# A change to a kernel

A Trainium2 kernel in raw Bass. Each change is traced through the code before it is run; then its result is given, and at the end why.

## The inputs

From the reference program:

~~~python
kernel_name = 'mk_xattn_ffn_d2_seqx_r4_22eaa5'
~~~

The reference program's inputs, by name, type and shape:

~~~text
x: float32 [4, 1024, 256]
ctx_1024: float32 [4, 77, 256]
mask_1x1xSxS2_fk1: float32 [1, 1, 1024, 77]
mask_Bx1xSxS2_bk1: bool [4, 1, 1024, 77]
L0_xattn_wq_w: float32 [256, 256]
L0_xattn_wq_b: float32 [256]
L0_xattn_wk_w: float32 [256, 256]
L0_xattn_wk_b: float32 [256]
L0_xattn_wv_w: float32 [256, 256]
L0_xattn_wv_b: float32 [256]
L0_xattn_wo_w: float32 [256, 256]
L0_xattn_wo_b: float32 [256]
L0_ffn_router: float32 [256, 8]
L0_ffn_experts_gate: float32 [8, 256, 128]
L0_ffn_experts_up: float32 [8, 256, 128]
L0_ffn_experts_down: float32 [8, 128, 256]
L0_ffn_shared_gate: float32 [256, 256]
L0_ffn_shared_up: float32 [256, 256]
L0_ffn_shared_down: float32 [256, 256]
L1_xattn_Wq: float32 [256, 256]
L1_xattn_bq: float32 [256]
L1_xattn_Wk: float32 [256, 256]
L1_xattn_bk: float32 [256]
L1_xattn_Wv: float32 [256, 256]
L1_xattn_bv: float32 [256]
L1_xattn_Wo: float32 [256, 256]
L1_xattn_bo: float32 [256]
L1_ffn_ln1_g: float32 [256]
L1_ffn_ln1_b: float32 [256]
L1_ffn_w1: float32 [1024, 256]
L1_ffn_b1: float32 [1024]
L1_ffn_ln2_g: float32 [1024]
L1_ffn_ln2_b: float32 [1024]
L1_ffn_w2: float32 [256, 1024]
L1_ffn_b2: float32 [256]
~~~

## The kernel

This version passes the check below. Parts that the changes do not touch are left out, as marked.

~~~python
from contextlib import ExitStack
import numpy as np
import concourse.bass as bass
from concourse import mybir
F32 = mybir.dt.float32
F32R = mybir.dt.float32r
BF16 = mybir.dt.bfloat16
U8 = mybir.dt.uint8
ALU = mybir.AluOpType
ACT = mybir.ActivationFunctionType
AX = mybir.AxisListType
P = 128
B, SQ, D = 4, 1024, 256
# ... lines 14 to 17 left out
T = B * SQ // P
# ... lines 19 to 56 left out
def count(eng, sem, n):
    if n > 0:
        eng.wait_ge(sem, n)
# ... lines 60 to 84 left out
def factors(dve, sb, tiles, v, y, n, s_y, s_f, to=("rs", "nm")):
# ... lines 86 to 126 left out
def diagonal(pool, sb, t, done):
    pool.tensor_scalar(sb["dg"][t % 2][:], sb["ident"][:], sb["sa"][:, 2, t:t + 1], 1.0, ALU.mult,
# ... lines 129 to 151 left out
def keys_phase(nc, dram, sb):
    with ExitStack() as ctx:
# ... lines 154 to 164 left out
        pst = lambda n, s: ctx.enter_context(nc.psum_tensor(n + sb["tag"], s, F32))
# ... lines 166 to 189 left out
        def _(pool):
# ... lines 191 to 193 left out
            pool.memset(sb["ident"][:], 0.0).then_inc(s_c, 1)
# ... lines 195 to 215 left out
            pool.affine_select(out=sb["ident"][:], in_=sb["ident"][:], compare_op=ALU.not_equal, fill=1.0,
# ... lines 217 to 230 left out
        def _(act):
# ... lines 232 to 239 left out
            for b in range(B):
# ... lines 241 to 243 left out
                act.activation(rep[b % 2][:, :, 0:HG * SK].rearrange("p g (a n) -> p g a n", n=SK),
                               c.broadcast_to([P, G, HG, SK]), ACT.Copy)
                act.activation(rep[b % 2][:, :, HG * SK:CK * P], sb["ctx"][:, :, 0:CK * P - HG * SK],
                               ACT.Copy).then_inc(s_rep, 1)
# ... lines 248 to 274 left out
            dve.wait_ge(sb["x_in"][0], 16)
            for t in range(TB):
                last = dve.bn_stats(st[:, t, :], sb["x"][:, t, :])
            last.then_inc(s_bn, 1)
            values(2)
            dve.wait_ge(s_bn, 1)
            for t in range(TB):
                last = dve.bn_aggr(sb["mv"][:, t, :], st[:, t, :])
            last.then_inc(s_bn, 1)
            dve.wait_ge(s_bn, 2)
            variance(dve, sb, first, vr[:], s_var)
            values(3)
            factors(dve, sb, first, vr[:], yr[:], 0, s_y, s_f)
        @block.tensor
        def _(pe):
            pe.wait_ge(s_bvb, 1)
            for k in range(G):
                mm = pe.matmul(po[:, 0:D], bvb[:, k, :], aw[:, k, 3 * D:4 * D], start=(k == 0), stop=(k == G - 1))
            mm.then_inc(s_bo, 1)
            for g in range(G):
                for k in range(G):
                    mm = pe.matmul(pk[:, g, 0:B * SK], aw[:, k, D + g * P:D + (g + 1) * P], sb["ctx"][:, k, :],
                                   start=(k == 0), stop=(k == G - 1))
                mm.then_inc(s_kt, 1)
            for b in range(B):
                pe.wait_ge(s_rep, b + 1)
                if b >= 2:
                    pe.wait_ge(s_vb, b - 1)
                for c in range(CK):
                    h = first_pair(c) * QH
                    for k in range(G):
                        wv = aw[:, k, 2 * D:3 * D].rearrange("p (g w) -> p g w", g=G)[:, :, h:h + P // 2]
                        mm = pe.matmul(pv[:, b % 2, c * P:(c + 1) * P], rep[b % 2][:, k, c * P:(c + 1) * P],
                                       wv, start=(k == 0), stop=(k == G - 1))
                mm.then_inc(s_v, 1)
def weight_piece(sb, low, n):
    if n < CH:
        return sb["W"][:, n, low * G * D:(low + 1) * G * D].rearrange("p (k d) -> p k d", d=D)
    c = 2 * (n - CH)
    return sb["W"][:, c:c + 2, 2 * G * D + low * D:2 * G * D + (low + 1) * D]
def raw_part(sb, n):
    return sb["rep"][n // 2][:, (n % 2) * PIECE:(n % 2 + 1) * PIECE].rearrange("p (k d) -> p k d", d=D)
def raw_piece(dram, n):
    if n < CH:
        return dram["gu"][:, n * D:(n + 1) * D].rearrange("(k p) d -> p k d", p=P)
    c = 2 * (n - CH)
    return dram["dn"][c * P:(c + 2) * P, :].rearrange("(c p) d -> p c d", p=P)
def attention_phase(nc, dram, sb, layer):
    tag = sb["tag"]
    spent, sb["spent"] = sb["spent"] if layer else [], [] if layer else sb["spent"]
    with ExitStack() as ctx:
        sem = lambda n: taken(ctx, nc, sb, n + tag)
        sbt = lambda n, s, d=F32: ctx.enter_context(nc.sbuf_tensor(n + tag, s, d))
        pst = lambda n, s, d=F32: ctx.enter_context(nc.psum_tensor(n + tag, s, d))
        (early_st, early_mv, factor_step, powers_ok, gathered, padded, logged, refined, normed, xt_ps, xt_sb, q_ps, q_sb, scored, masked, maxed, shifted, exped, pt_ps, pt_sb,
         weighed, recips, o_norm, projected, biased, added, stated) = (sem(n) for n in (
             "early_st", "early_mv", "factor_step", "powers_ok", "gathered", "padded", "logged", "refined", "normed", "xt_ps", "xt_sb", "q_ps", "q_sb", "scored", "masked", "maxed", "shifted",
             "exped", "pt_ps", "pt_sb", "weighed", "recips", "o_norm", "projected", "biased", "added", "stated"))
        if layer == 1:
            (x_normed, x_step, x_biased, rows_ok, x_max, x_unit, x_inverse, x_round, x_diag) = (sem(n) for n in (
                "x_normed", "x_step", "x_biased", "rows_ok", "x_max", "x_unit", "x_inverse", "x_round", "x_diag"))
            first_joined = sem("first_joined")
        NS = HG * SK
        QS = HQ * SK
        chunks = [(g, c) for g in range(G) for c in range(CK)]
        J = -(-len(chunks) // 4)
        pair = lambda n, s: [sbt(f"{n}{i}", s) for i in range(2)]
        turned = sb["sx"][1][:].rearrange("p j d -> p (j d)")
        xn, xt = ([turned[:, (2 * n + i) * D:(2 * n + i + 1) * D] for i in range(2)] for n in range(2))
        q, ot, rc = (pair(n, [P, D]) for n in ("q", "ot", "rc"))
        sm = pair("sm", [P, G, NS])
        mx = pair("mx", [P, G, HG])
        pr = pair("pr", [P, G, CK * P])
        if layer == 0:
            spare = sb["V1"][:].rearrange("p b g c w -> p (b g c w)").rearrange("p (u n w) -> p u n w", u=2, w=P)
            pt = [spare[:, i, :, :] for i in range(2)]
        else:
            pt = [buffer[:].rearrange("p (n w) -> p n w", w=P) for buffer in sb["rep"]]
        st = pair("st", [P, 6])
        pA = pst("pA", [P, 512])
# ... lines 355 to 360 stand in the diff
                "first_step", "abs_sums", "abs_total", "quant_step", "clipped", "y_in"))
            s_scaled = sem("scaled")
            rowsum, wsc, wabs = sbt("w_rowsum", [P, 4]), sbt("w_scale", [P, 2]), sbt("w_abs", [P, 2])
            halves = [slice(i * HID, (i + 1) * HID) for i in range(2)]
            yb = [sb["ha"][:, a * TB:(a + 1) * TB, :] for a in range(TOPK)]
            raw = [sb[n][:].rearrange("p k n -> p (k n)") for n in ("w1", "w2")]
            rounded = [sb[n][:].rearrange("p k n -> p (k n)") for n in ("q1", "q2")]
            ABS, TOTAL, ROWS = (4, 5, 6, 7), 8, (9, 10, 12, 13, 14, 15)
            SCALES, CLIPS, ROUNDS = (24, 25, 28, 29), (26, 27, 30, 31), (27, 28, 31, 32)
            UNITS, ROUND_X, JOINS = (24, 25, 26, 27), (28, 29), (-1, 1, 3, 5)
        block = ctx.enter_context(nc.Block())
        aw, bqkv, bo = sb["aw"][layer], sb["bqkv"][layer], sb["bo"][layer]
        X, K, V, sel, MV = sb["x"], sb["K"], sb["V"], sb["sel"], sb["mv"]
        batch = lambda b: slice(b * TB, (b + 1) * TB)
        four = lambda n: slice(n * ST, (n + 1) * ST)
        own_norm, mlp_norm = ("rs", "nm"), ("rs_x", "nm_x")
        if layer == 0:
            turns = [(batch(b), -1 if b == 1 else TB * (b - 1), own_norm) for b in range(1, B)]
        else:
            turns = [(slice(AHEAD, ST), -3, own_norm), (slice(ST, TB), -1, own_norm)]
            turns += [(four(n), ST * n - 5, own_norm) for n in range(TB // ST, T // ST)]
            turns += [(four(n), ST * n + 5, mlp_norm) for n in range(T // ST - 1)]
            turns.sort(key=lambda turn: turn[1])
        turned_by = lambda t, to: max([n + 1 for n, (of, _, what) in enumerate(turns) if what == to and of.start <= t],
                                      default=0)
        FIRST = turns[0][0].start
        def normed_at(t):
            return [t - TB - 2] if 0 <= t - TB - 2 < XT else []
        vr = [sbt(f"var{b}", [P, TB]) for b in range(len(turns))]
        powers = sbt("powers", [P, TB])
        early = sbt("early", [P, T, 6])
        def ahead(t):
            if layer == 0:
                n, many = (TB + 2 * (t + 4), 2) if t < 0 else (2 * TB + t, 1)
                return [n + i for i in range(many) if n + i < T]
            if t in (-3, -1):
                return list(range(AHEAD, ST) if t == -3 else range(ST, TB))
            return [TB + t] if 0 <= t < T - TB else []
        of_chunks = lambda j: range(4 * j, min(4 * j + 4, len(chunks)))
        rounds = [[(h + r, h) for h in range(PAIRS)] for r in range(2)]
        @block.sync
        def _(sp):
            if layer == 0:
                rows = lambda ap: ap.rearrange("(k p) n -> p k n", p=P)
                sp.dma_start(sb["rt"][:], rows(dram["rt"])).then_inc(sb["moe_in"], 16)
                sp.dma_start(sb["aw"][1][:], rows(dram["aw"][1])).then_inc(sb["att_in"][1], 16)
                sp.dma_start(sb["m1"][:], rows(dram["m1"])).then_inc(sb["att_in"][1], 16)
                sp.wait_ge(sb["zeros_ok"], 1)
                blocks = NE * REGION // GW // ZEROINGS
                for n in range(max(ZEROINGS, PIECES)):
                    if n < PIECES:
                        if n >= RAW:
                            sp.wait_ge(sb["split_low"], n - RAW + 1)
                        sp.dma_start(raw_part(sb, n % RAW), raw_piece(dram, n)).then_inc(sb["raw_in"][n % RAW], 16)
                    if n < ZEROINGS:
                        sp.wait_ge(added, n + 1)
                        sp.dma_start(dram["slots"][n * blocks * GW:(n + 1) * blocks * GW, :]
                                     .rearrange("(n p j) d -> p n (j d)", p=P, j=ST),
                                     sb["sx"][0][:].rearrange("p (a j) d -> p a (j d)", a=1).broadcast_to([P, blocks, ST * ROW])
                                     ).then_inc(sb["zeroed"], 16)
                sp.wait_ge(sb["zeroed"], 16 * ZEROINGS)
            else:
                rows = lambda ap: ap.rearrange("(k p) n -> p k n", p=P)
                for a in range(TOPK):
                    sp.dma_start(yb[a], mixed_rows(dram, a, TB, TB)).then_inc(y_in, 16)
                for name in ("w1", "w2"):
                    sp.dma_start(sb[name][:], rows(dram[name])).then_inc(sb["w_in"], 16)
                for name in MLP_ROWS:
                    sp.dma_start(sb[name][:], dram[name].broadcast_to(list(sb[name].shape))).then_inc(sb["mlp_in"], 16)
        @block.gpsimd
        def _(pool):
            clear_spent(pool, spent)
            for u in range(2):
                pool.memset(pr[u][:, :, NS:CK * P], 0.0).then_inc(padded, 1)
            pool.memset(powers[:], -0.5).then_inc(powers_ok, 1)
            def shift(t, u, g):
                pool.wait_ge(maxed, G * t + g + 1)
                heads = sm[u][:, g, :].rearrange("p (h k) -> p h k", k=SK)
                pool.tensor_tensor(heads, heads,
                                   mx[u][:, g, :].rearrange("p (h a) -> p h a", a=1).broadcast_to([P, HG, SK]),
# ... lines 441 to 465 left out
                if a == 0:
                    pool.wait_ge(sb["y_in"][2], 16 * TOPK)
                else:
                    pool.wait_ge(first_joined, ST - AHEAD + 1 + a)
                pool.tensor_tensor(of, of, sb["rep"][a][:, 0:ST * D], ALU.add).then_inc(first_joined, 1)
            def rows_of(t):
                if t == ROWS[0]:
                    pool.wait_ge(sb["mlp_in"], 16 * len(MLP_ROWS))
                    pool.wait_ge(s_q, 2)
                    pool.tensor_scalar(sb["clip"][:], sb["wsi"][:], 1e-5, None, ALU.mult).then_inc(rows_ok, 1)
                for n, name in enumerate(("g1", "c1")):
                    if t == ROWS[n]:
                        pool.tensor_scalar(sb[name][:], sb[name][:], sb["wsi"][:, 0:1], None, ALU.mult).then_inc(rows_ok, 1)
                for n in range(4):
                    if t == ROWS[2 + n]:
                        row = sb[("g2", "c2")[n // 2]][:, n % 2 * 512:(n % 2 + 1) * 512]
                        pool.tensor_scalar(row, row, sb["wsi"][:, 1:2], None, ALU.mult).then_inc(rows_ok, 1)
            def between(t):
                if t in JOINS:
                    join(JOINS.index(t), 0)
                rows_of(t)
                for n in normed_at(t - 1):
                    pool.wait_ge(x_normed, n + 1)
                    offset_x(pool, sb, n, x_biased)
                if t in ROUND_X:
                    pool.wait_ge(x_inverse, 1)
                    for n in range(2):
                        round_x(pool, sb, 2 * ROUND_X.index(t) + n, x_round)
            def behind(t):
                if t in JOINS:
                    join(JOINS.index(t), 1)
                for b, a, when in ((2, 0, 0), (2, 1, 2), (3, 0, 4), (3, 1, 6)):
                    if t == when:
                        fetch(pool, dram, sb, b, a)
                for n in normed_at(t - 1):
                    if n == 0:
                        pool.wait_ge(rows_ok, 3)
                    pool.wait_ge(x_normed, n + 1)
                    scale_x(pool, sb, n, x_step)
                    shift_x(pool, sb, n, 2 * n + 1, x_step)
                if t == T:
                    for n in range(READY):
                        diagonal(pool, sb, n, x_diag)
            def open_norms(t):
                for n, (of, turn, to) in enumerate(turns):
                    if t == turn:
                        if to == own_norm:
                            pool.wait_ge(early_mv, of.stop - FIRST)
                        else:
                            pool.wait_ge(gathered, of.stop)
                        open_norm(pool, sb, of, vr[n][:, 0:of.stop - of.start], factor_step, to)
            def close_norms(t):
                for n, (of, turn, to) in enumerate(turns):
                    if t == turn + 1:
                        if n == 0:
                            pool.wait_ge(powers_ok, 1)
                        wide = of.stop - of.start
                        close_norm(pool, sb, of, vr[n][:, 0:wide], powers[:, 0:wide], n, factor_step, to)
            def step(t, u, has):
                if has(1):
                    shift(t + 1, 1 - u, 0)
                close_norms(t)
                if layer == 1:
                    between(t)
                if has(1):
                    shift(t + 1, 1 - u, 1)
                    bias(t + 1)
                if layer == 1:
                    behind(t)
                if layer == 1 and t == -3:
                    second_pair()
                    second_half(0)
                if layer == 1 and t == -2:
                    second_half(1)
                if layer == 0 and 0 <= t - SPLIT_FROM < PIECES:
                    residue(t - SPLIT_FROM)
                open_norms(t)
            lay_out_steps(step, 3, 1)
        @block.tensor
        def _(pe):
# ... lines 546 to 554 stand in the diff
                count(pe, q_sb, t)
                for g in range(G):
                    for k in range(G):
                        mm = pe.matmul(pA[:, D + g * P:D + (g + 1) * P], aw[:, k, g * P:(g + 1) * P],
                                       xt[u][:, k * P:(k + 1) * P], start=(k == 0), stop=(k == G - 1),
                                       skip_group_check=True)
                mm.then_inc(q_ps, 1)
            def scores(t, u):
                pe.wait_ge(q_sb, t + 1)
                count(pe, masked, G * t)
                for g in range(G):
                    for r in range(ROWS_OF_HEADS):
                        own = slice(r * QH, (r + 1) * QH)
                        mm = pe.matmul(pS[:, r, g * QS:(g + 1) * QS], q[u][own, g * P:(g + 1) * P],
                                       K[own, t // TB, g, :], start=True, stop=True, skip_group_check=True)
                mm.then_inc(scored, 1)
            def turn_p(t, u, j):
                if j == 0:
                    if t == 0:
                        pe.wait_ge(padded, 2)
# ... lines 575 to 580 stand in the diff
                    mm = pe.transpose(pT[:, (J * t + j) % 2, (n % 4) * P:(n % 4 + 1) * P],
                                      pr[u][:, g, c * P:(c + 1) * P], sb["ident"][:])
                mm.then_inc(pt_ps, 1)
            def weigh(t, u):
                count(pe, added, t)
                for g in range(G):
                    pe.wait_ge(pt_sb, J * t + g + 2)
                    for r in range(2):
                        for what in range(2):
                            for c, h in rounds[r]:
                                own = slice(h * QH, (h + 1) * QH)
                                of = slice((h - first_pair(c)) * QH, (h - first_pair(c) + 1) * QH)
                                left = sel[:, c, of] if what else V[:, t // TB, g, c, of]
                                at = what * D + g * P
                                mm = pe.matmul(pO[own, at:at + P], left, pt[u][:, g * CK + c, :],
                                               start=(g == 0 and r == 0 and what == 0), stop=(r == 1),
                                               skip_group_check=True)
                mm.then_inc(weighed, 1)
            def project(t, u):
                pe.wait_ge(o_norm, t + 1)
                for k in range(G):
                    mm = pe.matmul(pO[:, 0:D], ot[u][:, k * P:(k + 1) * P], aw[:, k, 3 * D:4 * D],
                                   start=(k == 0), stop=(k == G - 1), skip_group_check=True)
                mm.then_inc(projected, 1)
            def total():
                pe.wait_ge(s_abs, len(ABS))
                pe.matmul(pA[:, 0:4], sb["ones"][:], rowsum[:], start=True, stop=True).then_inc(s_tot, 1)
                pe.wait_ge(s_q, 1)
            def step(t, u, has):
                if has(0):
                    turn_p(t, u, 0)
# ... lines 612 to 617 stand in the diff
                    project(t - 1, 1 - u)
# ... lines 619 to 626 stand in the diff
                    weigh(t, u)
            lay_out_steps(step, 4, 1)
        @block.scalar
        def _(act):
            if layer == 0:
                act.preload_act_table_set("natural_log_exp_and_others")
            def norm(t, u):
                count(act, factor_step, 4 * turned_by(t, own_norm))
                count(act, xt_ps, t - 1)
                act.activation(xn[u], X[:, t, :], ACT.Identity, scale=sb["rs"][:, t:t + 1],
                               bias=sb["nm"][:, t:t + 1]).then_inc(normed, 1)
# ... lines 638 to 644 stand in the diff
                    count(act, pt_ps, J * (t - 1))
                act.activation(pr[u][:, g, 0:NS], sm[u][:, g, :], ACT.Exp).then_inc(exped, 1)
            def pt_out(t, u, j):
                if j == 0:
                    count(act, weighed, t - 1)
                act.wait_ge(pt_ps, J * t + j + 1)
                if layer == 1 and t == 0 and j == 0:
                    act.wait_ge(first_joined, ST - AHEAD + 1 + TOPK)
                lo, n = 4 * j, len(of_chunks(j))
                act.activation(pt[u][:, lo:lo + n, :].rearrange("p n t -> p (n t)"),
                               pT[:, (J * t + j) % 2, 0:n * P], ACT.Copy).then_inc(pt_sb, 1)
            def inverse(t, u):
                act.wait_ge(weighed, t + 1)
                act.activation(rc[u][:], pO[:, D:2 * D], ACT.Ln).then_inc(logged, 1)
                act.wait_ge(logged, t + 1)
                act.activation(rc[u][:], rc[u][:], ACT.Exp, scale=-1.0).then_inc(recips, 1)
            def round_weights(n):
                act.wait_ge(sb["raw_in"][n % RAW], 16 * (n // RAW + 1))
                act.activation(weight_piece(sb, 0, n), raw_part(sb, n % RAW), ACT.Copy).then_inc(sb["split_high"], 1)
            def step(t, u, has):
                if has(-1):
                    inverse(t - 1, 1 - u)
                if layer == 0 and 0 <= t - SPLIT_FROM < PIECES:
                    round_weights(t - SPLIT_FROM)
                if has(0):
                    pt_out(t, u, 0)
                    pt_out(t, u, 1)
                    pt_out(t, u, 2)
                if has(1):
                    exp(t + 1, 1 - u, 0)
                if has(3):
                    xt_out(t + 3, 1 - u)
                if has(1):
                    exp(t + 1, 1 - u, 1)
                if has(4):
                    norm(t + 4, u)
            def with_weights(t, u, has):
                step(t, u, has)
                if layer == 1:
                    for n in normed_at(t):
                        if n == 0:
                            act.wait_ge(joined, ST * TOPK)
                        act.wait_ge(factor_step, 4 * turned_by(n, mlp_norm))
                        norm_x(act, sb, n, x_normed)
                    if t in ABS:
                        n, half = ABS.index(t) // 2, halves[ABS.index(t) % 2]
                        act.wait_ge(sb["w_in"], 2 * 16)
                        act.activation(rounded[n][:, half], raw[n][:, half], ACT.Abs,
                                       accum_out=rowsum[:, ABS.index(t):ABS.index(t) + 1]).then_inc(s_abs, 1)
                    if t in ROUNDS:
                        n, half = ROUNDS.index(t) // 2, halves[ROUNDS.index(t) % 2]
                        act.wait_ge(s_clip, ROUNDS.index(t) + 1)
                        act.wait_ge(s_abs, len(ABS))
                        act.activation(rounded[n][:, half], raw[n][:, half], ACT.Copy, bias=-MAGIC)
            lay_out_steps(with_weights, 4, 1)
        @block.vector
        def _(dve):
            def mask(t, u, g):
                dve.wait_ge(scored, t + 1)
                count(dve, exped, G * (t - 2) + g + 1)
                if layer == 1 and t % TB == 0 and g == 0:
                    dve.wait_ge(s_m, 2 * (t // TB) + 2)
                every = sb["mask"][:, t if layer else t % TB, :].rearrange("p (a b k) -> p a b k", a=1, b=1)
                dve.tensor_tensor(sm[u][:, g, :].rearrange("p (b h k) -> p b h k", b=ROWS_OF_HEADS, k=SK),
                                  pS[:, :, g * QS:(g + 1) * QS].rearrange("p b (h k) -> p b h k", k=SK),
                                  every.broadcast_to([P, ROWS_OF_HEADS, HQ, SK]),
                                  ALU.min if layer else ALU.add).then_inc(masked, 1)
            def largest(t, u, g):
                dve.wait_ge(masked, G * t + g + 1)
                dve.tensor_reduce(mx[u][:, g, :], sm[u][:, g, :].rearrange("p (h k) -> p h k", k=SK),
                                  AX.X, ALU.max).then_inc(maxed, 1)
            def q_out(t, u):
                dve.wait_ge(q_ps, t + 1)
                count(dve, scored, t - 1)
                dve.tensor_tensor(q[u][:].rearrange("p (g n) -> p g n", g=G),
                                  pA[:, D:2 * D].rearrange("p (g n) -> p g n", g=G),
                                  bqkv[:, 0, :].rearrange("p (g a) -> p g a", a=1).broadcast_to([P, G, P]),
                                  ALU.add).then_inc(q_sb, 1)
            def refine(t, u):
                dve.wait_ge(recips, t + 1)
# ... lines 725 to 728 left out
            def normalise(t, u):
                count(dve, projected, t - 1)
# ... lines 731 to 763 left out
            def scales():
                dve.wait_ge(s_tot, 1)
                dve.tensor_reduce(wabs[:], pA[:, 0:4].rearrange("p (n h) -> p n h", h=2), AX.X, ALU.add).then_inc(s_q, 1)
# ... lines 767 to 828 left out
def moe_phase(nc, dram, sb):
    tag = sb["tag"]
    spent, sb["spent"] = sb["spent"], []
    with ExitStack() as ctx:
        sem = lambda n: taken(ctx, nc, sb, n + tag)
        sbt = lambda n, s, d=F32: ctx.enter_context(nc.sbuf_tensor(n + tag, s, d))
        pst = lambda n, s, d=F32: ctx.enter_context(nc.psum_tensor(n + tag, s, d))
# ... lines 836 to 960 left out
        def _(pe):
# ... lines 962 to 964 left out
            def turn(g, u, j, opening=False):
# ... lines 966 to 970 left out
                for k in range(G):
                    mm = pe.transpose(to[:, k * P:(k + 1) * P], rows[u][:, j, k * P:(k + 1) * P], sb["ident"][:])
# ... lines 973 to 979 left out
            def route_back(g):
                pe.wait_ge(l_sb, g + 1)
                for j in range(ST):
                    mm = pe.transpose(pL[:, j * P:(j + 1) * P], lg[:, j * P:(j + 1) * P], sb["ident"][:])
# ... lines 984 to 1054 left out
            def quad_turn(q, h, u):
                pe.wait_ge(loaded[u], 16 * (h + 1))
                pe.wait_ge(q_low, 2 * q + 1)
                for k in range(G):
                    for j in range(ST):
                        mm = pe.transpose(bX[k][:, j * P:(j + 1) * P], sx[u][:, j, k * P:(k + 1) * P], sb["ident"][:])
# ... lines 1061 to 1116 left out
        def _(act):
# ... lines 1118 to 1125 left out
            def x_high(g, u, j, opening=False):
                act.wait_ge(xt_ps, ST * g + j + 1)
                of = first_bank[j] if opening else pX[:, 0:D]
                act.activation(xh[u][:, :, j * P:(j + 1) * P], of.rearrange("p (k n) -> p k n", k=G),
                               ACT.Copy).then_inc(xh_ok, 1)
            def logits_out(g):
                act.wait_ge(l_ps, g + 1)
                act.activation(lg[:], pL[:], ACT.Copy).then_inc(l_sb, 1)
            def replicate(b):
                c = sb["ctx"][:, :, b * SK:(b + 1) * SK].rearrange("p g (a n) -> p g a n", a=1)
                act.activation(copies[b].rearrange("p g (a n) -> p g a n", n=SK), c.broadcast_to([P, G, TURNS, SK]),
                               ACT.Copy).then_inc(s_rep, 1)
# ... lines 1138 to 1144 left out
            def high(s, c):
# ... lines 1146 to 1148 left out
                act.activation(hh[c][:], hf[c][:], ACT.Copy).then_inc(hh_ok, 1)
# ... lines 1150 to 1180 left out
            def quad_high(q, u, k):
                act.wait_ge(q_turned, 2 * q + k + 1)
                act.activation(xh[u][:, k, :], bX[k][:], ACT.Copy).then_inc(q_high, 1)
            weights_at = {}
            def gate_up_weights(q, u):
                at = weights_at[q] = act.value_load(tab_w[0:1, q:q + 1], min_val=0, max_val=(NE - 1) * WC)
                act.wait_ge(q_gated, q + 1)
                act.activation(wb[u][:, 0:2 * G * D], flat_w[:, bass.ds(at, 2 * G * D)], ACT.Copy).then_inc(q_wg, 1)
            def down_weights(q, u):
                at = weights_at.pop(q)
                act.wait_ge(q_down, q + 1)
                act.activation(wb[u][:, 2 * G * D:WC], flat_w[:, bass.ds(at + 2 * G * D, 2 * D)], ACT.Copy).then_inc(q_wd, 1)
# ... lines 1193 to 1195 left out
            def quad_hh(q, u):
                act.wait_ge(q_mixed, q + 3)
                act.wait_ge(q_down, q + 1)
                act.activation(hh[u][:], hf[u][:], ACT.Copy).then_inc(q_hh, 1)
# ... lines 1200 to 1452 left out
def mlp_phase(nc, dram, sb):
    with ExitStack() as ctx:
        sem = lambda n: ctx.enter_context(nc.semaphore(n + "_m"))
        sbt = lambda n, s, d=F32: ctx.enter_context(nc.sbuf_tensor(n + "_m", s, d))
        pst = lambda n, s, d=F32: ctx.enter_context(nc.psum_tensor(n + "_m", s, d))
# ... lines 1458 to 1478 left out
        pA = pst("pA", [P, 2, D])
# ... lines 1480 to 1532 left out
        def _(pe):
            def turn_x(p):
                count(pe, qx_ok, 2 * p + 2 - QUAD)
                count(pe, qat_sb, p)
                for n in range(2):
                    for k in range(G):
                        mm = pe.transpose(pA[:, n, k * P:(k + 1) * P], ha[:, 2 * p + n, k * P:(k + 1) * P], sb["ident"][:])
                mm.then_inc(qat_ps, 1)
            def offset(t, u):
                count(pe, diag_ok, t + 1 - READY)
                count(pe, gelu_ok, t - 1)
# ... lines 1544 to 1554 left out
            def turn_h(t, u):
                pe.wait_ge(qh_ok, t + 1)
                count(pe, qct_sb, t)
                for k in range(KH):
                    mm = pe.transpose(pC[:, k * P:(k + 1) * P], hn[u][:, k * P:(k + 1) * P], sb["ident"][:])
                mm.then_inc(qct_ps, 1)
            def down(t, u):
                pe.wait_ge(qct_sb, t + 1)
                count(pe, y_ok, t)
# ... lines 1564 to 1566 left out
            def step(t, u, has):
# ... lines 1568 to 1571 left out
                if has(5):
                    if (t + 5) % 2 == 0:
                        turn_x((t + 5) // 2)
# ... lines 1575 to 1579 left out
        def _(act):
            act.preload_act_table_set("gelu_and_others")
            def x_turned(p):
                act.wait_ge(qat_ps, p + 1)
                count(act, up_ps, 2 * (p - 1))
                act.activation(qat[p % 2][:].rearrange("p n k q -> p (n k q)"), pA[:].rearrange("p n d -> p (n d)"),
                               ACT.Copy, bias=-MAGIC).then_inc(qat_sb, 1)
            def h_rounded(t, u):
                act.wait_ge(hs_ok, t + 1)
                act.activation(hn[u][:], hn[u][:], ACT.Copy, bias=MAGIC, scale=col(sc[u], 2)).then_inc(qh_ok, 1)
            def squares(t, u):
                act.wait_ge(mean_ok, t + 1)
                count(act, squared, t)
                act.activation(sq[:], ge[u][:], ACT.Square, bias=col(se[u], 1),
                               accum_out=col(se[u], 2)).then_inc(squared, 1)
            def h_turned(t, u):
                act.wait_ge(qct_ps, t + 1)
                count(act, down_ps, t - 1)
                act.activation(qct[u][:].rearrange("p k n -> p (k n)"), pC[:], ACT.Copy, bias=-MAGIC).then_inc(qct_sb, 1)
            def gelu(t, u):
                act.wait_ge(up_ps, t + 1)
                count(act, squared, t - 1)
                count(act, centred, t - 1)
# ... lines 1603 to 1622 left out
        def _(dve):
# ... lines 1624 to 1626 left out
            def centre(t, u):
                dve.wait_ge(mean_ok, t + 1)
                count(dve, qct_ps, t - 1)
# ... lines 1630 to 1654 left out
            def units(t):
# ... lines 1656 to 1658 left out
                if phase < 2:
                    first = q * QUAD + 2 * phase
                    count(dve, x_step, 2 * (first + 2 - XT))
# ... lines 1662 to 1683 left out
def build(nc, dram):
    with ExitStack() as ctx:
        sb = {"spent": []}
# ... lines 1687 to 1694 left out
        keep("ident", [P, P])
# ... lines 1696 to 1796 left out
~~~

## The check

Each version is built for the chip and then run in the instruction-level simulator with its race detector on. The run must end, and the outputs must be finite and agree with the reference within bounds. A version can fail by a data race, a semaphore race, a deadlock, NaN or inf, wrong values, a read of memory that it has not written, or a refusal by the build. The simulator fills memory that was never written with NaN and refuses most reads of bytes that still belong to an earlier tile.

## Change 1, to the kernel above

~~~diff
--- before.py
+++ after.py
@@ -355,6 +355,7 @@
         pO = pst("pO", [P, 512])
         pS = pst("pS", [P, 4, 512])
         pT = pst("pT", [P, 2, 512])
+        spare_half = lambda t: pT[:, (J * (t - 3) + J - 1) % 2, D:2 * D]
         joined = sem("joined")
         if layer == 1:
             s_m, s_abs, s_tot, s_q, s_clip, y_in = (sem(n) for n in (
@@ -546,9 +547,9 @@
             def turn_x(t, u):
                 pe.wait_ge(normed, t + 1)
                 count(pe, xt_sb, t)
-                count(pe, q_sb, t)
+                count(pe, pt_sb, J * (t - 3) + J - 2)
                 for k in range(G):
-                    mm = pe.transpose(pA[:, k * P:(k + 1) * P], xn[u][:, k * P:(k + 1) * P], sb["ident"][:])
+                    mm = pe.transpose(spare_half(t)[:, k * P:(k + 1) * P], xn[u][:, k * P:(k + 1) * P], sb["ident"][:])
                 mm.then_inc(xt_ps, 1)
             def queries(t, u):
                 pe.wait_ge(xt_sb, t + 1)
@@ -575,6 +576,7 @@
                     pe.wait_ge(exped, G * t + 1)
                 if j == 1:
                     pe.wait_ge(exped, G * t + 2)
+                    pe.wait_ge(xt_sb, min(t + 3, T))
                 count(pe, pt_sb, J * t + j - 1)
                 for n in of_chunks(j):
                     g, c = chunks[n]
@@ -612,6 +614,8 @@
                     turn_p(t, u, 1)
                 if has(2):
                     queries(t + 2, u)
+                if has(3):
+                    turn_x(t + 3, 1 - u)
                 if has(0):
                     turn_p(t, u, 2)
                 if has(-1):
@@ -619,8 +623,6 @@
                 if layer == 1 and t == TOTAL:
                     pe.wait_ge(q_sb, t + 3)
                     total()
-                if has(3):
-                    turn_x(t + 3, 1 - u)
                 if has(2):
                     scores(t + 2, u)
                 if has(0):
@@ -638,7 +640,7 @@
             def xt_out(t, u):
                 act.wait_ge(xt_ps, t + 1)
                 count(act, q_ps, t - 1)
-                act.activation(xt[u], pA[:, 0:D], ACT.Copy).then_inc(xt_sb, 1)
+                act.activation(xt[u], spare_half(t), ACT.Copy).then_inc(xt_sb, 1)
             def exp(t, u, g):
                 act.wait_ge(shifted, G * t + g + 1)
                 if g == 0:
~~~

### Trace

1. The hunks, in order.
   - A new name `spare_half(t)` is columns D:2D (256:512) of `pT` slot `(J*(t-3)+J-1)%2`.
   - `turn_x` drops its `q_sb` wait, gains `pt_sb >= J*(t-3)+J-2`, and writes `spare_half(t)` instead of `pA[:, 0:D]`.
   - `turn_p` with j=1 gains `xt_sb >= min(t+3, T)`.
   - PE `step` calls `turn_x(t+3)` between `queries(t+2)` and `turn_p(t,2)`, and no longer after `total()`.
   - `xt_out` reads `spare_half(t)`.

2. Sizes. D=256 and P=128, so G=2. `weigh` waits for `pt_sb` at J*t+3 with g=1, and `pt_out` runs for j=0,1,2, so J=3. CK's own line is left out. `wv` takes P//2 columns for a chunk and `rounds` uses chunks h and h+1 for each head row. With four `pS` rows (QH=32, PAIRS=4), CK=5. That gives 10 chunks: j=0 and j=1 hold four each, j=2 holds two. So `turn_p(t,2)` writes columns 0:256, and `pt_out` with n=2 reads the same columns. The half 256:512 is free for that turn.

3. Slots. At PE step s, `turn_x(s+3)` uses (3s+2)%2, the slot of `turn_p(s,2)`. At s=0 both use slot 0, at s=1 slot 1, at s=28 slot 0. One slot is 512 fp32, one 2 KiB bank. The prologue tiles 0, 1, 2 use slots 1, 0, 1.

4. Is the slot free when `turn_x(s+3)` writes? Its previous full user is `turn_p(s,0)`, read by `pt_out(s,0)`, the increment number 3s+1 of `pt_sb`. The new wait is 3(s+3-3)+1 = 3s+1, which matches. For tiles 0..2 it is -8, -5, -2, and `count` skips it. There `count(pe, xt_sb, t)` protects: tile 2 waits for 2, beyond the read of tile 0 from slot 1.

5. Can ACT read one half while PE writes the other? The Trainium skill's PSUM page makes disjoint columns of one bank × quadrant collide too. `turn_p(s,2)` follows `turn_x(s+3)` into this bank, and `xt_ps` has already been incremented. ACT, however, issues `pt_out(s,2)` before `xt_out(s+3)`, and `pt_out(s,2)` waits for `pt_ps >= 3s+3`. ACT's queue is strict FIFO, so the read of the spare half starts after the last transpose of `turn_p(s,2)` is complete. Closed by `act.wait_ge(pt_ps, J * t + j + 1)`.

6. Next writers. `turn_p(s+1,0)` uses the other bank. `turn_p(s+1,1)` uses (3s+4)%2, the spare half's bank, and waits for `xt_sb >= s+4`, exactly `xt_out(s+3)`. Its `pt_sb >= 3s+3` covers `pt_out(s,2)`. `turn_x(s+4)` goes to the other bank. First trip: `turn_p(0,0)` writes slot 0, last read by `xt_out(1)`; PE had already waited for `xt_sb >= 2` in `turn_x(2)`. `turn_p(0,1)` writes slot 1 after `xt_sb >= 3`. With T=32, `turn_p(29,1)` waits for 32 and `turn_p(31,1)` also for 32, which is the full count.

7. Do the transposes damage each other's values? A transpose may clear has_written bits of the bank, but not data. Nothing accumulates in `pT`, so both halves keep their numbers.

8. Does the earlier position deadlock? `turn_x(s+3)` needs `normed >= s+4`, issued at the end of ACT step s-1. ACT work there needs PE step s-1 or earlier: `pt_out(s-1,2)` and, for `norm`, `xt_ps >= s+2`. The printed pool order puts `close_norms(s-1)` before `shift(s,1)`, and `turn_p(s,1)` already needs the exp behind that shift. Tile 8 in layer 1, for example, is closed at pool step 4 and needed at PE step 5. `turn_p(s,1)` needs `xt_out(s+2)` from ACT step s-1, fed by `turn_x(s+2)` in PE step s-1 and `q_ps >= s+1` from PE step s-2. No cycle.

9. Was the dropped `q_sb` wait carrying anything else? `queries` keeps its own `count(pe, q_sb, t)` before writing `pA`. `total()` at t=TOTAL=8 waits for `q_sb >= 11`, so the DVE read of `pA` is over before `pA[:, 0:4]` is written, and `s_q` holds PE until the sum has been read. ACT now has no read of `pA`. `xt` reuse stays held by `q_ps >= t-1`, and `xn` reuse by `xt_ps >= t-1`.

10. Operands: fp32 transposes into PSUM and an ACT read of 256 contiguous fp32 values are legal. J and `pT` exist before use. No space is added.

11. Forecast: nothing found fails. The riskiest access is `xt_out(s+3)` reading a bank that `turn_p(s,2)` also writes. It is closed before by `pt_out(s,2)`'s `pt_ps` wait and after by `pe.wait_ge(xt_sb, min(t + 3, T))`. The residual doubt is CK, inferred as 5. The version should pass.

Verdict before the run: it passes the check (chance of passing: 90 in 100).

### Result

The version passed the check. It also gave the right result on a Trainium2 chip.

## Why change 1 passed

A near version failed with a data race:

~~~text
PsumBankConflict: PSUM bank conflict (core 0): Activation READ(pT_a0) and the earlier PE WRITE(pT_a0) both use PSUM bank 6, partitions 0-31, and nothing orders them: the earlier instruction is PE instruction #92 and engine Activation is only synchronized with PE instructions through #90.
Prior Instruction I-625 :  PE Matmult out=[dt.float32@pT_a0_set+384:[[1024, 128], [1, 128]]] in=[dt.float32@ident_set:[[128, 128], [1, 128]], dt.float32@sx1_set+384:[[1088, 128], [1, 128]]] start_tensor_calc=True stop_tensor_calc=True is_transpose=True tile_size=(128, 128) tile_position=(0, 0)  update:S[xt_ps_a0]++1
[cut]
~~~

From that version to this one:

~~~diff
--- before.py
+++ after.py
@@ -548,4 +548,5 @@
                 pe.wait_ge(normed, t + 1)
                 count(pe, xt_sb, t)
+                count(pe, pt_sb, J * (t - 3) + J - 2)
                 for k in range(G):
                     mm = pe.transpose(spare_half(t)[:, k * P:(k + 1) * P], xn[u][:, k * P:(k + 1) * P], sb["ident"][:])
@@ -614,8 +615,8 @@
                 if has(2):
                     queries(t + 2, u)
+                if has(3):
+                    turn_x(t + 3, 1 - u)
                 if has(0):
                     turn_p(t, u, 2)
-                if has(3):
-                    turn_x(t + 3, 1 - u)
                 if has(-1):
                     project(t - 1, 1 - u)
~~~

`spare_half(t)` shares a PSUM bank with `turn_p(s, 2)`. The PSUM skill page decides the case: TensorE writing while ScalarE reads one bank and quadrant collides, even at disjoint columns.

The near version called `turn_x(s+3)` after `turn_p(s, 2)`. Its message names a PE transpose, #92, writing `pT_a0_set+384` from `sx1_set+384`. That is the k=1 transpose of an odd tile into slot 0, likely tile 3 at s=0. Activation is synchronized only through #90, likely the last transpose of `turn_p(0, 2)`. The reader is then likely `pt_out(0, 2)`, whose `pt_ps` wait does not cover the later `turn_x`.

This version puts `turn_x(t + 3, 1 - u)` first. `act.wait_ge(pt_ps, J * t + j + 1)` at j=2 now also covers those transposes, and ACT's in-order queue keeps `xt_out` behind `pt_out(s, 2)`.

In the near version the wait in `turn_p(s, 2)`, `pt_sb >= 3s+1`, stood ahead of `turn_x` and covered `pt_out(s, 0)`. After the move the added `count(pe, pt_sb, J * (t - 3) + J - 2)` gives the same 3s+1 for tile s+3. The following write to the bank, `turn_p(s+1, 1)`, waits for `xt_sb >= s+4`, capped at 32. Moving the call without that wait is not run.

The trace in hindsight. Step 5 decided it, with steps 4 and 6 closing the bank before and after: 3s+1 for `pt_out(s, 0)`, 3s+3 for `turn_p(s, 2)`, s+4 for `xt_out(s+3)`. Step 2 inferred CK=5 from values not printed; step 8's tile 8 example also rests on ST, which is not printed. The pass fits CK=5 and agrees with step 8's finding of no cycle; the separate chip run also gave the right result.

To carry over. When a PE write moves into the unused half of a PSUM bank that ScalarE reads, place it before the PE write whose semaphore releases that read, and check the waits for the previous reader and the next writer by bank rather than by column.
